# A change to a kernel

A Trainium2 kernel in raw Bass. Each change is traced through the code before it is run; then its result is given, and at the end why.

## The inputs

The reference program's inputs, by name, type and shape:

~~~text
x: float32 [2, 128, 256]
ctx_2048: float32 [2, 2048, 256]
mask_BxS2_bk0: bool [2, 2048]
L0_attn_in_proj_w: float32 [256, 1024]
L0_attn_conv_w: float32 [512, 1, 4]
L0_attn_conv_b: float32 [512]
L0_attn_x_proj_w: float32 [512, 160]
L0_attn_dt_proj_w: float32 [128, 512]
L0_attn_dt_proj_b: float32 [512]
L0_attn_out_proj_w: float32 [512, 256]
L0_attn_A_log: float32 [512, 16]
L0_attn_D_param: float32 [512]
L0_ffn_gate_w: float32 [16, 256]
L0_ffn_w13: float32 [16, 352, 256]
L0_ffn_w2: float32 [16, 256, 176]
L0_ffn_sw13: float32 [704, 256]
L0_ffn_sw2: float32 [256, 352]
~~~

## The kernel

This version passes the check below. Parts that the changes do not touch are left out, as marked.

~~~python
from contextlib import ExitStack
import concourse.bass as bass
from concourse import mybir
F32 = mybir.dt.float32
BF16 = mybir.dt.bfloat16
U8 = mybir.dt.uint8
ALU = mybir.AluOpType
ACT = mybir.ActivationFunctionType
AX = mybir.AxisListType
def build(nc, x, ctx_t, ctx_n, mask, in_w, chan, x_w, dt_w, out_w, gate_w, w13, w2, out):
    P = 128
    B, T, D = x.shape
    KEYS = ctx_n.shape[1]
    KD = D // P
    KB = KEYS // 512
    C = out_w.shape[0]
    CT = C // P
    R = dt_w.shape[0]
    N = (x_w.shape[1] - R) // 2
    TAPS = 4
    E = gate_w.shape[1]
    PAIRS = w13.shape[0]
    I = w13.shape[3] // 2
    TOPK = 6
    HC = [(0, P), (P, P), (2 * P, 2 * I - 2 * P)]
    SCALE = float(D) ** -0.5
    LN_EPS, RMS_EPS = 1e-5, 1e-6
    MASKED = -1e30
    NBC = 2 * N * T // 512
    with ExitStack() as ctx:
# ... lines 31 to 34 left out
        def sem(name):
            return ctx.enter_context(nc.semaphore(name))
        work = psum("work", [P, 4, 512])
        tr_ps = psum("tr_ps", [P, 512])
        xt_ps = psum("xt_ps", [P, 512])
        tok_ps = psum("tok_ps", [P, 512])
        acc_ps = psum("acc_ps", [P, 512])
# ... lines 42 to 47 stand in the diff
        ctx_len = KD * KEYS
        def ctxT_sb(b):
            return big[:, 2 * b * ctx_len:(2 * b + 1) * ctx_len].rearrange("p (c k) -> p c k", c=KD)
        def ctxN_sb(b):
            return big[:, (2 * b + 1) * ctx_len:(2 * b + 2) * ctx_len].rearrange("p (c d) -> p c d", d=D)
        def w13_sb(p):
            n = KD * 4 * I
            return big[:, p * n:(p + 1) * n].rearrange("p (c e i) -> p c e i", c=KD, e=2)
        def w2_off(p):
            return w13_len + (PAIRS - 1 - p) * 3 * D
        def w2_sb(p):
            return big[:, w2_off(p):w2_off(p) + 3 * D].rearrange("p (c d) -> p c d", c=3)
        inw_sb = sb("inw_sb", [P, KD, 2 * C])
        xw_sb = sb("xw_sb", [P, CT, R + 2 * N])
        dtw_sb = sb("dtw_sb", [P, C])
# ... lines 63 to 66 left out
        half_sb = sb("half_sb", [P, CT, TAPS + 1])
        negA_sb = sb("negA_sb", [P, CT, N])
        ones_bf = sb("ones_bf", [1, P], BF16)
        ident = sb("ident", [P, P])
        ident_bf = sb("ident_bf", [P, P], BF16)
        pick = sb("pick", [3 * 2 * N, 2 * N], BF16)
# ... lines 73 to 83 left out
        xT_sb = sb("xT_sb", [P, B, KD, T])
        probs = sb("probs", [P, 2, KEYS])
        p_sb = probs[:, 0, :]
        pT_sb = probs[:, 1, :].rearrange("p (c t) -> p c t", t=T)
        bc0 = sb("bc0", [P, 2 * N * T])
        bc_sb = [bc0[:, :], probs[:, :, :].rearrange("p a k -> p (a k)")]
        mx4 = sb("mx4", [P, B, KB])
# ... lines 91 to 97 left out
        hpad = sb("hpad", [P, CT, T + TAPS - 1])
        cg = sb("cg", [P, CT, T])
        th = sb("th", [P, CT, T])
        thg = sb("thg", [P, CT, T])
        z_sb = sb("z_sb", [P, CT, T])
        u_sb = sb("u_sb", [P, B, CT, T])
# ... lines 104 to 108 left out
        rr = sb("rr", [P, B, 3])
        dtn = sb("dtn", [P, R])
        dtT = sb("dtT", [P, T])
        bcn = sb("bcn", [P, 2, N])
        bcr = sb("bcr", [P, 2, N])
        parts = sb("parts", [P, 3, 2, N], BF16)
        partsT = sb("partsT", [3 * 2 * N, T], BF16)
        dA = sb("dA", [P, 2, N, T])
        st = sb("st", [P, 2, N, T])
        mask_u8 = st[0:1, 0].rearrange("p n t -> p (n t)")[:, 0:B * KEYS // 4].bitcast(U8)
        y_sb = sb("y_sb", [P, T])
# ... lines 120 to 124 left out
        mask_sb = ffn_buf[0:1, 0:B * KEYS // 2].bitcast(BF16)
# ... lines 126 to 136 left out
        cw = sb("cw", [P, B, E + 2])
        ld_x, ld_mask, ld_inw, ld_chan = sem("ld_x"), sem("ld_mask"), sem("ld_inw"), sem("ld_chan")
# ... lines 139 to 156 stand in the diff
                tke_ready tkr_ready cw_ready cw_const sentinel
                gu_ready tg_ready t1_ready hf_ready tr_ready hT_ready w2_done fin_ready""".split():
            s[name] = sem(name)
        bn_done = [sem(f"bn_done{l}") for l in range(3)]
        var_ready = [sem(f"var_ready{l}") for l in range(3)]
        ve_ready = [sem(f"ve_ready{l}") for l in range(3)]
        rstd_ready = [sem(f"rstd_ready{l}") for l in range(3)]
# ... lines 164 to 169 stand in the diff
            def load_ctx(b):
                src = ctx_t[b].rearrange("(c p) k -> p c k", p=P)
                for j in range(KB):
                    sp.dma_start(ctxT_sb(b)[:, :, j * 512:(j + 1) * 512],
                                 src[:, :, j * 512:(j + 1) * 512]).then_inc(ld_ctxT[b][j], 16)
                nat = ctx_n[b].rearrange("(c p) d -> p c d", p=P)
                half = KEYS // P // 2
                for j in range(2):
                    sp.dma_start(ctxN_sb(b)[:, j * half:(j + 1) * half, :],
                                 nat[:, j * half:(j + 1) * half, :]).then_inc(ld_ctxN[b][j], 16)
            sp.dma_start(x_sb[:, :, :], x.rearrange("b t d -> t b d")).then_inc(ld_x, 16)
            sp.dma_start(mask_u8[:, :], mask).then_inc(ld_mask, 16)
            load_ctx(0)
            sp.dma_start(inw_sb[:, :, :], in_w.rearrange("(c p) n -> p c n", p=P)).then_inc(ld_inw, 16)
            sp.dma_start(chan_sb[:, :, :], chan).then_inc(ld_chan, 16)
            sp.dma_start(xw_sb[:, :, :], x_w.rearrange("(c p) n -> p c n", p=P)).then_inc(ld_xw, 16)
            sp.dma_start(dtw_sb[:, :], dt_w).then_inc(ld_dtw, 16)
            load_ctx(1)
# ... lines 188 to 199 stand in the diff
            early2 = [p for p in range(PAIRS) if w2_off(p) >= 4 * ctx_len]
            for p in early:
# ... lines 202 to 204 left out
            sp.wait_ge(s["readout_ready"], 2)
            for p in range(PAIRS):
# ... lines 207 to 215 left out
        def _(pool):
# ... lines 217 to 223 left out
            def rsqrt_var(l, b):
                pool.wait_ge(var_ready[l], b + 1)
                g.tensor_scalar(ve[:, b, l:l + 1], mv[:, b, l, 1:2], LN_EPS, None, ALU.add).then_inc(ve_ready[l], 1)
                pool.wait_ge(ve_ready[l], b + 1)
                g.tensor_tensor(rstd[:, b, l:l + 1], ve[:, b, l:l + 1], neghalf[:, 0:1],
                                ALU.pow).then_inc(rstd_ready[l], 1)
            def rsqrt_rms(b):
                pool.wait_ge(s["ss_ready"], 3 * (b + 1))
                g.tensor_scalar(sse[:, b, :], ss[:, b, :], RMS_EPS, None, ALU.add).then_inc(s["sse_ready"], 1)
                pool.wait_ge(s["sse_ready"], b + 1)
                g.tensor_tensor(rr[:, b, :], sse[:, b, :], neghalf[:, :], ALU.pow).then_inc(s["rr_ready"], 1)
# ... lines 235 to 244 stand in the diff
            rsqrt_var(0, 0)
# ... lines 246 to 260 stand in the diff
            a = nc.scalar
            def xT_copy(l, b):
                act.wait_ge(xT_psum[l], b + 1)
                a.copy(xT_sb[:, b].rearrange("p c t -> p (c t)"), xt_ps[:, 0:D]).then_inc(xT_ready[l], 1)
            def softmax_exp(b):
                act.wait_ge(s["nm_ready"], b + 1)
                for j in range(KB):
                    a.activation(p_sb[:, j * 512:(j + 1) * 512], work[:, j, :], ACT.Exp, bias=nm[:, b:b + 1],
                                 scale=SCALE, accum_out=sum4[:, b, j:j + 1]).then_inc(s["probs_ready"], 1)
# ... lines 270 to 307 stand in the diff
                    act.wait_ge(s["dt_ready"], b + 1)
                if k >= 2:
                    act.wait_ge(s["scan_done"], k - 1)
                for n in range(N):
                    last = a.activation(dA[:, k % 2, n, 1:T], dt_sb[:, b, i, 1:T], ACT.Exp,
                                        scale=negA_sb[:, i, n:n + 1])
                last.then_inc(s["dA_ready"], 1)
            def gate_exp(b):
                act.wait_ge(s["nlg_ready"], b + 1)
                a.activation(ex[:, :], lg_ps, ACT.Exp, bias=nlg[:, b:b + 1],
                             accum_out=exs[:, :]).then_inc(s["ex_ready"], 1)
            def ffn_tanh(b, p):
                for e in range(2):
                    k = 2 * (PAIRS * b + p) + e
# ... lines 322 to 324 left out
                    a.activation(tg[:, k % 4, :], work[:, k % 4, 0:I], ACT.Tanh, scale=0.5).then_inc(s["tg_ready"], 1)
            def hT_copy(b, p):
                k = PAIRS * b + p
                act.wait_ge(s["tr_ready"], k + 1)
                if k >= 2:
                    act.wait_ge(s["w2_done"], k - 1)
                a.copy(hT[:, k % 2, 0:2 * P], tr_ps[:, 0:2 * P]).then_inc(s["hT_ready"], 1)
# ... lines 332 to 366 stand in the diff
            decays(1, 1)
            ffn_tanh(0, 0)
            for p in range(1, PAIRS):
# ... lines 370 to 373 left out
            hT_copy(0, PAIRS - 1)
            xT_copy(2, 1)
# ... lines 376 to 380 left out
            hT_copy(1, PAIRS - 1)
        @block.vector
        def _(dve):
# ... lines 384 to 388 left out
            def ln_apply(l, b, src):
                if l:
                    dve.wait_ge(xT_psum[l - 1], b + 1)
# ... lines 392 to 401 stand in the diff
                v.tensor_scalar(nm[:, b:b + 1], mx[:, b:b + 1], -SCALE, None, ALU.mult).then_inc(s["nm_ready"], 1)
                v.tensor_scalar(valid[:, b:b + 1], mx[:, b:b + 1], 0.1 * MASKED, None,
                                ALU.is_gt).then_inc(s["valid_ready"], 1)
            def pT_copy(b, j):
                dve.wait_ge(s["pT_psum"], KB * b + j + 1)
                v.tensor_copy(probs[:, 1, j * 512:(j + 1) * 512], work[:, j, :]).then_inc(s["pT_dve"], 1)
            def attn_sums(b):
                dve.wait_ge(s["probs_ready"], KB * (b + 1))
                v.reduce_sum(rsum[:, b:b + 1], sum4[:, b, :], AX.X).then_inc(s["sum_done"], 1)
# ... lines 411 to 414 left out
                v.tensor_tensor(rvalid[:, b:b + 1], rinv[:, b:b + 1], valid[:, b:b + 1],
                                ALU.mult).then_inc(s["rvalid_ready"], 1)
            def residual1(b):
                dve.wait_ge(s["readout_ready"], b + 1)
                dve.wait_ge(s["rvalid_ready"], b + 1)
                v.scalar_tensor_tensor(out=x1_sb[:, b, :], in0=ro_ps, scalar=rvalid[:, b:b + 1],
                                       in1=x_sb[:, b, :], op0=ALU.mult, op1=ALU.add).then_inc(s["x1_ready"], 1)
                dve.wait_ge(s["x1_ready"], b + 1)
                ln_stats(1, b, x1_sb[:, b, :])
# ... lines 424 to 452 stand in the diff
                v.tensor_copy(parts[:, 0], bcn[:, :, :]).then_inc(s["part0"], 1)
                dve.wait_ge(s["part0"], b + 1)
                v.tensor_tensor(bcr[:, :, :], bcn[:, :, :], parts[:, 0], ALU.subtract).then_inc(s["rest1"], 1)
                dve.wait_ge(s["rest1"], b + 1)
                v.tensor_copy(parts[:, 1], bcr[:, :, :]).then_inc(s["part1"], 1)
                dve.wait_ge(s["part1"], b + 1)
# ... lines 459 to 479 stand in the diff
                dve.wait_ge(s["q_ready"], b + 1)
                dve.wait_ge(s["ln_ready"], b + 1)
                v.tensor_tensor(dt_sb[:, b], z_sb[:, :, :], th[:, :, :], ALU.add).then_inc(s["dt_ready"], 1)
                dve.wait_ge(s["dt_ready"], b + 1)
                v.tensor_tensor(dtu_sb[:, b], dt_sb[:, b], u_sb[:, b], ALU.mult).then_inc(s["dtu_ready"], 1)
            def scan(b, i):
                k = CT * b + i
                cm = bc_sb[b][:, N * T:2 * N * T]
                flat = st[:, k % 2].rearrange("p n t -> p (n t)")
                dve.wait_ge(s["dA_ready"], k + 1)
                dve.wait_ge(s["dBu_ready"], k + 1)
                v.tensor_tensor_scan(flat, dA[:, k % 2].rearrange("p n t -> p (n t)"), flat, 0.0,
# ... lines 492 to 508 stand in the diff
            def residual2(b):
                dve.wait_ge(s["op_ready"], b + 1)
                v.tensor_tensor(x2_sb[:, b, :], op_ps, x1_sb[:, b, :], ALU.add).then_inc(s["x2_ready"], 1)
# ... lines 512 to 514 left out
            def route(b):
                dve.wait_ge(s["lg_ready"], b + 1)
                v.tensor_reduce(nlg[:, b:b + 1], lg_ps, AX.X, ALU.max, negate=True).then_inc(s["nlg_ready"], 1)
# ... lines 518 to 539 left out
            def ffn_h(b, p):
                if p == 0:
                    dve.wait_ge(s["cw_ready"], b + 1)
                k0 = 2 * (PAIRS * b + p)
                for k in (k0, k0 + 1):
                    dve.wait_ge(s["tg_ready"], k + 1)
                    v.scalar_tensor_tensor(out=tg[:, k % 4, :], in0=tg[:, k % 4, :], scalar=1.0,
                                           in1=work[:, k % 4, 0:I], op0=ALU.add, op1=ALU.mult)\
                        .then_inc(s["t1_ready"], 1)
                if k0 >= 4:
                    dve.wait_ge(s["tr_ready"], k0 // 2 - 1)
                for k in (k0, k0 + 1):
                    e = k - k0
                    dve.wait_ge(s["t1_ready"], k + 1)
                    v.scalar_tensor_tensor(out=h_sb[:, (k0 // 2) % 2, e * I:(e + 1) * I], in0=tg[:, k % 4, :],
                                           scalar=cw[:, b, 2 * p + e:2 * p + e + 1],
                                           in1=work[:, k % 4, I:2 * I], op0=ALU.mult, op1=ALU.mult)\
                        .then_inc(s["hf_ready"], 1)
            def finish(b):
                dve.wait_ge(s["w2_done"], PAIRS * (b + 1))
                v.tensor_tensor(fin_sb[:, b, :], acc_ps[:, b * D:(b + 1) * D], x2_sb[:, b, :],
                                ALU.add).then_inc(s["fin_ready"], 1)
            v.memset(ones_bf[:, :], 1.0).then_inc(s["ones_ready"], 1)
            v.memset(hpad[:, :, 0:TAPS - 1], 0.0).then_inc(s["pads_ready"], 1)
# ... lines 564 to 570 left out
            ln_stats(0, 1, x_sb[:, 1, :])
# ... lines 572 to 579 stand in the diff
            v.tensor_tensor(tmp_pick[:, :], ident[0:3 * Q, 0:Q], ident[0:3 * Q, Q:2 * Q],
                            ALU.add).then_inc(s["pick_half"], 1)
# ... lines 582 to 588 stand in the diff
            dve.wait_ge(ld_chan, 16)
            v.tensor_scalar(half_sb[:, :, :], chan_sb[:, :, 0:TAPS + 1], 0.5, None, ALU.mult)\
                .then_inc(s["half_ready"], 1)
# ... lines 592 to 629 stand in the diff
            residual2(1)
            finish(0)
            route(1)
            for p in range(PAIRS):
                ffn_h(1, p)
            finish(1)
        @block.tensor
        def _(pe):
            t_ = nc.tensor
            def xT(l, b):
                pe.wait_ge(xn_ready[l], b + 1)
                if l == 0 and b == 0:
                    pe.wait_ge(s["ident_ready"], 1)
# ... lines 643 to 720 stand in the diff
                pe.wait_ge(ld_outw, 16)
                for i in range(CT):
                    last = t_.matmul(op_ps, sg_sb[:, b, i, :], outw_sb[:, i, :], start=(i == 0), stop=(i == CT - 1))
                last.then_inc(s["op_ready"], 1)
            def router(b):
                xT(2, b)
                pe.wait_ge(xT_ready[2], b + 1)
                pe.wait_ge(ld_gw, 16)
# ... lines 729 to 747 stand in the diff
                    pe.wait_ge(s["hT_ready"], 2 * k)
# ... lines 749 to 756 stand in the diff
                    last = t_.matmul(acc_ps[:, b * D:(b + 1) * D], hT[0:m, k % 2, c * P:(c + 1) * P],
# ... lines 758 to 780 stand in the diff
    import concourse.bacc as bacc
    from concourse.bass_utils import run_bass_kernel_spmd as run
    a = {k: np.asarray(v) for k, v in inputs.items()}
    C = a["L0_attn_out_proj_w"].shape[0]
# ... lines 785 to 788 left out
    E, I2, D = a["L0_ffn_w13"].shape
    I = I2 // 2
    sw13 = a["L0_ffn_sw13"].reshape(2, 2, I, D).transpose(1, 0, 2, 3).reshape(2, I2, D)
    w13 = np.concatenate([a["L0_ffn_w13"], sw13], axis=0).reshape(-1, 2, I2, D).transpose(0, 3, 1, 2)
# ... lines 793 to 807 left out
~~~

## The check

Each version is built for the chip and then run in the instruction-level simulator with its race detector on. The run must end, and the outputs must be finite and agree with the reference within bounds. A version can fail by a data race, a semaphore race, a deadlock, NaN or inf, wrong values, a read of memory that it has not written, or a refusal by the build. The simulator fills memory that was never written with NaN and refuses most reads of bytes that still belong to an earlier tile. The race detector takes semaphore waits and drains, with what follows from them, as order. Queue order serves between TensorE's matmuls and transposes, except in the row-tile case below; on another engine it does not order a compute instruction's write after an earlier compute instruction's read, whatever the distance. It also counts as data races, when nothing orders them, two engines on one PSUM bank and 32-partition quadrant, reads included; two matmuls from different row tiles of one tiling mode into one bank and quadrant; and two Pool instructions in which different Q7 cores both read or both write the same 16 partitions, the cores being counted from each operand's start partition. A wait on an engine's compute instruction covers its earlier compute instructions. Most reads of SBUF or PSUM bytes last written under another tensor's name are refused, padding included.

## Change 1, to the kernel above

~~~diff
--- before.py
+++ after.py
@@ -42,6 +42,13 @@
         ro_ps = tok_ps[:, 0:D]
         op_ps = tok_ps[:, D:2 * D]
         lg_ps = xt_ps[:, 256:256 + E]
+        xp_ps = xt_ps[:, D:D + R + 2 * N]
+        h_ps = acc_ps
+        z_ps = acc_ps
+        gate_ps = tr_ps
+        dtT_ps = tr_ps[:, 0:T]
+        partsT_ps = tr_ps[0:6 * N, T:T + T // 2].bitcast(BF16)
+        bc_ps = [tr_ps, acc_ps]
         w13_len = PAIRS * KD * 4 * I
         w2_len = PAIRS * 3 * D
         big = sb("big", [P, w13_len + w2_len])
@@ -139,18 +146,17 @@
         ld_xw, ld_dtw, ld_outw, ld_gw = sem("ld_xw"), sem("ld_dtw"), sem("ld_outw"), sem("ld_gw")
         ld_ctxT = [[sem(f"ld_ctxT{b}{j}") for j in range(KB)] for b in range(B)]
         ld_ctxN = [[sem(f"ld_ctxN{b}{j}") for j in range(2)] for b in range(B)]
-        ld_w13 = [sem(f"ld_w13_{p}") for p in range(PAIRS)]
-        ld_w2 = [sem(f"ld_w2_{p}") for p in range(PAIRS)]
+        ld_ffn = [sem(f"ld_ffn{p}") for p in range(PAIRS)]
         stored = sem("stored")
         s = {}
         for name in """zeroed ident_ready ident_bf_ready pick_half pick_ready mask_ready ones_ready consts_ready
                 half_ready A_exp A_ready pads_ready dA0_ready
                 scores_ready max4_done max_done nm_ready valid_ready probs_ready pT_psum pT_act pT_dve
                 readout_ready sum_done rinv_done rvalid_ready x1_ready
-                h_ready gate_ready hpad_ready tap_act tap_done tanh_h u_ready tanh_g sg_ready
+                h_ready gate_ready hpad_ready tap0_done tap_done tanh_h u_ready tanh_g sg_ready
                 xp_ready ss_ready sse_ready rr_ready dtn_ready bcn_ready part0 rest1 part1 part2
                 dtT_psum dtT_ready partsT_psum partsT_ready z_psum z_ready abs_ready e_ready w_ready nc_ready
-                ln_ready q_ready dt_ready dtu_ready bc_psum bcB_ready bcC_ready
+                ln_ready q_ready dt_ready dtu_ready bc_psum bc_even bc_odd y_psum
                 dA_ready dBu_ready scan_done mulC_done y_ready y2_ready yg_ready
                 op_ready x2_ready
                 lg_ready nlg_ready ex_ready exr_ready sc_ready v8_ready v8s_ready tks_ready rep_ready chosen_ready
@@ -164,6 +170,16 @@
         xn_ready = [sem(f"xn_ready{l}") for l in range(3)]
         xT_psum = [sem(f"xT_psum{l}") for l in range(3)]
         xT_ready = [sem(f"xT_ready{l}") for l in range(3)]
+        on_pe = [True] * CT + [False] * CT
+        def state_used(eng, k):
+            if on_pe[k]:
+                eng.wait_ge(s["y_psum"], sum(on_pe[:k + 1]))
+            else:
+                eng.wait_ge(s["y_ready"], k + 1 - sum(on_pe[:k + 1]))
+        def bc_copied(eng, b, n):
+            eng.wait_ge(s["bc_even"], NBC // 2 * b + (n + 1) // 2)
+            if n > 1:
+                eng.wait_ge(s["bc_odd"], NBC // 2 * b + n // 2)
         block = ctx.enter_context(nc.Block())
         @block.sync
         def _(sp):
@@ -188,12 +204,12 @@
             sp.dma_start(outw_sb[:, :, :], out_w.rearrange("(c p) n -> p c n", p=P)).then_inc(ld_outw, 16)
             sp.dma_start(gw_sb[:, :, :], gate_w.rearrange("(c p) n -> p c n", p=P)).then_inc(ld_gw, 16)
             def load_w13(p):
-                sp.dma_start(w13_sb(p), w13[p].rearrange("(c k) e i -> k c e i", k=P)).then_inc(ld_w13[p], 16)
+                sp.dma_start(w13_sb(p), w13[p].rearrange("(c k) e i -> k c e i", k=P)).then_inc(ld_ffn[p], 16)
             def load_w2(p):
                 rows = w2[p * 2 * I:(p + 1) * 2 * I, :]
                 sp.dma_start(w2_sb(p)[:, 0:2, :],
-                             rows[0:2 * P, :].rearrange("(c k) d -> k c d", k=P)).then_inc(ld_w2[p], 16)
-                sp.dma_start(w2_sb(p)[0:HC[2][1], 2, :], rows[2 * P:2 * I, :]).then_inc(ld_w2[p], 16)
+                             rows[0:2 * P, :].rearrange("(c k) d -> k c d", k=P)).then_inc(ld_ffn[p], 16)
+                sp.dma_start(w2_sb(p)[0:HC[2][1], 2, :], rows[2 * P:2 * I, :]).then_inc(ld_ffn[p], 16)
             sp.wait_ge(s["readout_ready"], 1)
             n13 = KD * 4 * I
             early = [p for p in range(PAIRS) if (p + 1) * n13 <= 2 * ctx_len]
@@ -235,10 +251,10 @@
             def inputs(b, i):
                 if i == 0:
                     pool.wait_ge(s["dtu_ready"], b + 1)
-                    pool.wait_ge(s["bcB_ready"], NBC // 2 * (b + 1))
+                    bc_copied(pool, b, NBC // 2)
                 k = CT * b + i
                 if k >= 2:
-                    pool.wait_ge(s["y_ready"], k - 1)
+                    state_used(pool, k - 2)
                 bm = bc_sb[b][:, 0:N * T].rearrange("p (n t) -> p n t", n=N)
                 g.tensor_tensor(st[:, k % 2], bm, dtu_sb[:, b, i:i + 1, :].to_broadcast([P, N, T]),
                                 ALU.mult).then_inc(s["dBu_ready"], 1)
@@ -246,15 +262,17 @@
             rsqrt_var(0, 1)
             rsqrt_var(1, 0)
             rsqrt_rms(0)
+            rsqrt_var(1, 1)
             inputs(0, 0)
             inputs(0, 1)
+            rsqrt_rms(1)
             inputs(0, 2)
-            rsqrt_var(1, 1)
             inputs(0, 3)
-            rsqrt_rms(1)
+            inputs(1, 0)
+            inputs(1, 1)
             rsqrt_var(2, 0)
-            for i in range(CT):
-                inputs(1, i)
+            inputs(1, 2)
+            inputs(1, 3)
             rsqrt_var(2, 1)
         @block.scalar
         def _(act):
@@ -270,38 +288,35 @@
             def pT_copy(b, j):
                 act.wait_ge(s["pT_psum"], KB * b + j + 1)
                 a.copy(probs[:, 1, j * 512:(j + 1) * 512], work[:, j, :]).then_inc(s["pT_act"], 1)
-            def front(b):
-                act.wait_ge(s["hpad_ready"], b + 1)
-                act.wait_ge(s["half_ready"], 1)
-                for i in range(CT):
-                    a.activation(cg[:, i, :], hpad[:, i, TAPS - 1:], ACT.Identity,
-                                 scale=half_sb[:, i, TAPS - 1:TAPS],
-                                 bias=half_sb[:, i, TAPS:TAPS + 1]).then_inc(s["tap_act"], 1)
+            def gate_tanh(b):
+                if b:
+                    act.wait_ge(s["dt_ready"], b)
                 act.wait_ge(s["gate_ready"], b + 1)
-                a.activation(thg[:, :, :].rearrange("p c t -> p (c t)"), work[:, 1, :], ACT.Tanh,
+                a.activation(thg[:, :, :].rearrange("p c t -> p (c t)"), gate_ps[:, :], ACT.Tanh,
                              scale=0.5).then_inc(s["tanh_g"], 1)
+            def conv_tanh(b):
                 act.wait_ge(s["tap_done"], (TAPS - 1) * CT * (b + 1))
                 a.activation(th[:, :, :], cg[:, :, :], ACT.Tanh).then_inc(s["tanh_h"], 1)
             def squares(b):
                 act.wait_ge(s["xp_ready"], b + 1)
                 for k, (lo, n) in enumerate([(0, R), (R, N), (R + N, N)]):
-                    a.activation(z_sb[:, 0, 0:n], work[:, 2, lo:lo + n], ACT.Square, scale=float(n) ** -0.5,
+                    a.activation(z_sb[:, k, 0:n], xp_ps[:, lo:lo + n], ACT.Square, scale=float(n) ** -0.5,
                                  accum_out=ss[:, b, k:k + 1]).then_inc(s["ss_ready"], 1)
-                    act.wait_ge(s["ss_ready"], 3 * b + k + 1)
             def dt_side(b):
                 act.wait_ge(s["dtT_psum"], b + 1)
-                a.copy(dtT[:, :], work[:, 2, 256:256 + T]).then_inc(s["dtT_ready"], 1)
-            def softplus(b):
+                a.copy(dtT[:, :], dtT_ps).then_inc(s["dtT_ready"], 1)
+            def softplus_exp(b):
                 act.wait_ge(s["z_ready"], b + 1)
                 a.activation(th[:, :, :], z_sb[:, :, :], ACT.Abs).then_inc(s["abs_ready"], 1)
                 act.wait_ge(s["abs_ready"], b + 1)
                 a.activation(thg[:, :, :], th[:, :, :], ACT.Exp, scale=-1.0).then_inc(s["e_ready"], 1)
+            def softplus_ln(b):
                 act.wait_ge(s["w_ready"], b + 1)
                 a.activation(th[:, :, :], cg[:, :, :], ACT.Ln).then_inc(s["ln_ready"], 1)
-            def c_copy(b, j):
-                act.wait_ge(s["bc_psum"], NBC * b + NBC // 2 + j + 1)
-                lo = (NBC // 2 + j) * 512
-                a.copy(bc_sb[b][:, lo:lo + 512], work[:, j, :]).then_inc(s["bcC_ready"], 1)
+            def bc_copy(b, j):
+                act.wait_ge(s["bc_psum"], NBC * b + j + 1)
+                a.copy(bc_sb[b][:, j * 512:(j + 1) * 512], bc_ps[j % 2][:, :])\
+                    .then_inc(s["bc_odd" if j % 2 else "bc_even"], 1)
             def decays(b, i):
                 k = CT * b + i
                 if i == 0:
@@ -332,35 +347,40 @@
                 m = HC[2][1]
                 a.copy(hT[0:m, k % 2, 2 * P:3 * P], tr_ps[0:m, 2 * P:3 * P]).then_inc(s["hT_ready"], 1)
             xT_copy(0, 0)
+            xT_copy(0, 1)
             softmax_exp(0)
             pT_copy(0, 0)
             pT_copy(0, 2)
             act.wait_ge(ld_chan, 16)
             a.activation(negA_sb[:, :, :], chan_sb[:, :, TAPS + 3:NCH], ACT.Exp).then_inc(s["A_exp"], 1)
             xT_copy(1, 0)
-            front(0)
+            gate_tanh(0)
+            conv_tanh(0)
+            softmax_exp(1)
             squares(0)
             dt_side(0)
-            softplus(0)
+            softplus_exp(0)
+            pT_copy(1, 0)
+            for j in (1, 3, 5):
+                bc_copy(0, j)
+            softplus_ln(0)
+            bc_copy(0, 7)
+            pT_copy(1, 2)
             act.wait_ge(s["A_ready"], 1)
             act.wait_ge(s["dA0_ready"], 2)
             decays(0, 0)
-            for j in range(4):
-                c_copy(0, j)
-            xT_copy(0, 1)
+            xT_copy(1, 1)
+            gate_tanh(1)
             decays(0, 1)
-            softmax_exp(1)
-            pT_copy(1, 0)
-            pT_copy(1, 2)
-            xT_copy(1, 1)
-            front(1)
+            conv_tanh(1)
             squares(1)
+            dt_side(1)
             decays(0, 2)
-            dt_side(1)
-            softplus(1)
+            softplus_exp(1)
+            softplus_ln(1)
+            for j in range(NBC):
+                bc_copy(1, j)
             decays(0, 3)
-            for j in range(4):
-                c_copy(1, j)
             decays(1, 0)
             xT_copy(2, 0)
             gate_exp(0)
@@ -392,10 +412,10 @@
                 dve.wait_ge(rstd_ready[l], b + 1)
                 v.tensor_scalar(xn_sb[:, b, :], src, mv[:, b, l, 0:1], rstd[:, b, l:l + 1],
                                 ALU.subtract, ALU.mult).then_inc(xn_ready[l], 1)
-            def score_max(b):
-                for j in range(KB):
-                    dve.wait_ge(s["scores_ready"], KB * b + j + 1)
-                    v.reduce_max(mx4[:, b, j:j + 1], work[:, j, :], AX.X).then_inc(s["max4_done"], 1)
+            def bank_max(b, j):
+                dve.wait_ge(s["scores_ready"], KB * b + j + 1)
+                v.reduce_max(mx4[:, b, j:j + 1], work[:, j, :], AX.X).then_inc(s["max4_done"], 1)
+            def row_max(b):
                 dve.wait_ge(s["max4_done"], KB * (b + 1))
                 v.reduce_max(mx[:, b:b + 1], mx4[:, b, :], AX.X).then_inc(s["max_done"], 1)
                 dve.wait_ge(s["max_done"], b + 1)
@@ -424,29 +444,33 @@
                 ln_apply(1, b, x1_sb[:, b, :])
             def conv(b):
                 dve.wait_ge(s["h_ready"], b + 1)
-                v.tensor_copy(hpad[:, :, TAPS - 1:], work[:, 0, :].rearrange("p (c t) -> p c t", c=CT))\
+                v.tensor_copy(hpad[:, :, TAPS - 1:], h_ps[:, :].rearrange("p (c t) -> p c t", c=CT))\
                     .then_inc(s["hpad_ready"], 1)
                 dve.wait_ge(s["hpad_ready"], b + 1)
-                dve.wait_ge(s["tap_act"], CT * (b + 1))
+                for i in range(CT):
+                    v.tensor_scalar(cg[:, i, :], hpad[:, i, TAPS - 1:], half_sb[:, i, TAPS - 1:TAPS],
+                                    half_sb[:, i, TAPS:TAPS + 1], ALU.mult, ALU.add).then_inc(s["tap0_done"], 1)
                 for k in range(TAPS - 1):
                     for i in range(CT):
                         if k:
                             dve.wait_ge(s["tap_done"], CT * ((TAPS - 1) * b + k - 1) + i + 1)
+                        else:
+                            dve.wait_ge(s["tap0_done"], CT * b + i + 1)
                         v.scalar_tensor_tensor(out=cg[:, i, :], in0=hpad[:, i, k:k + T],
                                                scalar=half_sb[:, i, k:k + 1], in1=cg[:, i, :],
                                                op0=ALU.mult, op1=ALU.add).then_inc(s["tap_done"], 1)
                 dve.wait_ge(s["tanh_g"], b + 1)
                 v.scalar_tensor_tensor(out=sg_sb[:, b].rearrange("p c t -> p (c t)"),
                                        in0=thg[:, :, :].rearrange("p c t -> p (c t)"), scalar=1.0,
-                                       in1=work[:, 1, :], op0=ALU.add, op1=ALU.mult).then_inc(s["sg_ready"], 1)
+                                       in1=gate_ps[:, :], op0=ALU.add, op1=ALU.mult).then_inc(s["sg_ready"], 1)
                 dve.wait_ge(s["tanh_h"], b + 1)
                 v.scalar_tensor_tensor(out=u_sb[:, b], in0=th[:, :, :], scalar=1.0, in1=cg[:, :, :],
                                        op0=ALU.add, op1=ALU.mult).then_inc(s["u_ready"], 1)
             def normed(b):
                 dve.wait_ge(s["rr_ready"], b + 1)
-                v.tensor_scalar(dtn[:, :], work[:, 2, 0:R], rr[:, b, 0:1], None, ALU.mult)\
+                v.tensor_scalar(dtn[:, :], xp_ps[:, 0:R], rr[:, b, 0:1], None, ALU.mult)\
                     .then_inc(s["dtn_ready"], 1)
-                v.tensor_tensor(bcn[:, :, :], work[:, 2, R:R + 2 * N].rearrange("p (a n) -> p a n", a=2),
+                v.tensor_tensor(bcn[:, :, :], xp_ps[:, R:R + 2 * N].rearrange("p (a n) -> p a n", a=2),
                                 rr[:, b, 1:3].unsqueeze(2).to_broadcast([P, 2, N]),
                                 ALU.mult).then_inc(s["bcn_ready"], 1)
                 dve.wait_ge(s["bcn_ready"], b + 1)
@@ -459,21 +483,23 @@
                 v.tensor_tensor(parts[:, 2], bcr[:, :, :], parts[:, 1], ALU.subtract).then_inc(s["part2"], 1)
             def partsT_copy(b):
                 dve.wait_ge(s["partsT_psum"], b + 1)
-                v.tensor_copy(partsT[:, :], tr_ps[0:6 * N, 0:T // 2].bitcast(BF16)).then_inc(s["partsT_ready"], 1)
+                v.tensor_copy(partsT[:, :], partsT_ps).then_inc(s["partsT_ready"], 1)
             def dt_bias(b):
                 dve.wait_ge(s["z_psum"], b + 1)
-                v.tensor_tensor(z_sb[:, :, :], work[:, 3, :].rearrange("p (c t) -> p c t", c=CT),
+                v.tensor_tensor(z_sb[:, :, :], z_ps[:, :].rearrange("p (c t) -> p c t", c=CT),
                                 chan_sb[:, :, TAPS + 1:TAPS + 2].to_broadcast([P, CT, T]),
                                 ALU.add).then_inc(s["z_ready"], 1)
-            def b_copy(b, j):
+            def bc_copy(b, j):
                 dve.wait_ge(s["bc_psum"], NBC * b + j + 1)
-                v.tensor_copy(bc_sb[b][:, j * 512:(j + 1) * 512], work[:, j, :]).then_inc(s["bcB_ready"], 1)
-            def softplus(b):
+                v.tensor_copy(bc_sb[b][:, j * 512:(j + 1) * 512], bc_ps[j % 2][:, :])\
+                    .then_inc(s["bc_odd" if j % 2 else "bc_even"], 1)
+            def softplus_w(b):
                 dve.wait_ge(s["e_ready"], b + 1)
                 v.tensor_scalar(cg[:, :, :], thg[:, :, :], 1.0, None, ALU.add).then_inc(s["w_ready"], 1)
                 dve.wait_ge(s["w_ready"], b + 1)
                 v.scalar_tensor_tensor(out=thg[:, :, :], in0=cg[:, :, :], scalar=-1.0, in1=thg[:, :, :],
                                        op0=ALU.add, op1=ALU.subtract).then_inc(s["nc_ready"], 1)
+            def softplus_sum(b):
                 dve.wait_ge(s["nc_ready"], b + 1)
                 v.scalar_tensor_tensor(out=z_sb[:, :, :], in0=z_sb[:, :, :], scalar=0.0, in1=thg[:, :, :],
                                        op0=ALU.max, op1=ALU.subtract).then_inc(s["q_ready"], 1)
@@ -492,17 +518,21 @@
                                      ALU.mult, ALU.add).then_inc(s["scan_done"], 1)
                 dve.wait_ge(s["scan_done"], k + 1)
                 if i == 0:
-                    dve.wait_ge(s["bcC_ready"], NBC // 2 * (b + 1))
+                    bc_copied(dve, b, NBC)
                 v.tensor_tensor(flat, flat, cm, ALU.mult).then_inc(s["mulC_done"], 1)
-                dve.wait_ge(s["mulC_done"], k + 1)
-                if k:
+                if not on_pe[k]:
+                    dve.wait_ge(s["mulC_done"], k + 1)
                     dve.wait_ge(s["y2_ready"], k)
-                v.reduce_sum(y_sb[:, :], st[:, k % 2].rearrange("p n t -> p t n"), AX.X).then_inc(s["y_ready"], 1)
-                dve.wait_ge(s["y_ready"], k + 1)
+                    v.reduce_sum(y_sb[:, :], st[:, k % 2].rearrange("p n t -> p t n"), AX.X)\
+                        .then_inc(s["y_ready"], 1)
+            def gated(b, i):
+                k = CT * b + i
+                state_used(dve, k)
                 if k:
                     dve.wait_ge(s["yg_ready"], k)
                 v.scalar_tensor_tensor(out=y2_sb[:, :], in0=u_sb[:, b, i], scalar=chan_sb[:, i, TAPS + 2:TAPS + 3],
-                                       in1=y_sb[:, :], op0=ALU.mult, op1=ALU.add).then_inc(s["y2_ready"], 1)
+                                       in1=work[:, i, 0:T] if on_pe[k] else y_sb[:, :],
+                                       op0=ALU.mult, op1=ALU.add).then_inc(s["y2_ready"], 1)
                 dve.wait_ge(s["y2_ready"], k + 1)
                 v.scalar_tensor_tensor(out=sg_sb[:, b, i], in0=y2_sb[:, :], scalar=0.5, in1=sg_sb[:, b, i],
                                        op0=ALU.mult, op1=ALU.mult).then_inc(s["yg_ready"], 1)
@@ -572,8 +602,9 @@
             ln_apply(0, 0, x_sb[:, 0, :])
             ln_apply(0, 1, x_sb[:, 1, :])
             dve.wait_ge(ld_mask, 16)
-            v.tensor_scalar(mask_sb[:, :], mask_u8[:, :], 1.0, -MASKED, ALU.subtract, ALU.mult)\
-                .then_inc(s["mask_ready"], 1)
+            for b in range(B):
+                v.tensor_scalar(mask_sb[:, b * KEYS:(b + 1) * KEYS], mask_u8[:, b * KEYS:(b + 1) * KEYS],
+                                1.0, -MASKED, ALU.subtract, ALU.mult).then_inc(s["mask_ready"], 1)
             dve.wait_ge(s["ident_ready"], 1)
             v.tensor_copy(ident_bf[:, :], ident[:, :]).then_inc(s["ident_bf_ready"], 1)
             Q = 2 * N
@@ -582,7 +613,9 @@
             dve.wait_ge(s["pick_half"], 1)
             v.tensor_tensor(pick[:, :], tmp_pick[:, :], ident[0:3 * Q, 2 * Q:3 * Q],
                             ALU.add).then_inc(s["pick_ready"], 1)
-            score_max(0)
+            for j in range(KB):
+                bank_max(0, j)
+            row_max(0)
             pT_copy(0, 1)
             pT_copy(0, 3)
             attn_sums(0)
@@ -592,38 +625,49 @@
             dve.wait_ge(s["A_exp"], 1)
             v.tensor_scalar(negA_sb[:, :, :], negA_sb[:, :, :], -1.0, None, ALU.mult).then_inc(s["A_ready"], 1)
             residual1(0)
+            bank_max(1, 0)
+            bank_max(1, 1)
             dve.wait_ge(s["half_ready"], 1)
             dve.wait_ge(s["pads_ready"], 1)
             conv(0)
+            bank_max(1, 2)
+            bank_max(1, 3)
+            row_max(1)
             normed(0)
             partsT_copy(0)
             dt_bias(0)
-            for j in range(4):
-                b_copy(0, j)
-            softplus(0)
-            scan(0, 0)
-            score_max(1)
-            scan(0, 1)
             pT_copy(1, 1)
+            bc_copy(0, 0)
+            softplus_w(0)
+            bc_copy(0, 2)
+            softplus_sum(0)
+            bc_copy(0, 4)
+            bc_copy(0, 6)
             pT_copy(1, 3)
             attn_sums(1)
             residual1(1)
+            scan(0, 0)
             conv(1)
+            gated(0, 0)
             normed(1)
             partsT_copy(1)
+            scan(0, 1)
+            dt_bias(1)
+            softplus_w(1)
+            softplus_sum(1)
+            gated(0, 1)
             scan(0, 2)
-            dt_bias(1)
-            for j in range(4):
-                b_copy(1, j)
-            softplus(1)
+            gated(0, 2)
             scan(0, 3)
+            gated(0, 3)
             residual2(0)
             dve.wait_ge(s["sentinel"], 2)
             dve.wait_ge(s["cw_const"], 1)
             route(0)
             for i in range(CT):
+                ffn_h(0, 2 * i)
                 scan(1, i)
-                ffn_h(0, 2 * i)
+                gated(1, i)
                 ffn_h(0, 2 * i + 1)
             for p in range(2 * CT, PAIRS):
                 ffn_h(0, p)
@@ -643,78 +687,95 @@
                 for c in range(KD):
                     last = t_.transpose(xt_ps[:, c * P:(c + 1) * P], xn_sb[:, b, c * P:(c + 1) * P], ident[:, :])
                 last.then_inc(xT_psum[l], 1)
-            def attention(b):
-                xT(0, b)
-                pe.wait_ge(xT_ready[0], b + 1)
-                pe.wait_ge(s["mask_ready"], 1)
-                pe.wait_ge(s["ones_ready"], 1)
+            def scores(b, j):
+                if j == 0:
+                    pe.wait_ge(xT_ready[0], b + 1)
                 if b:
-                    pe.wait_ge(s["bcC_ready"], NBC // 2 * b)
-                for j in range(KB):
-                    pe.wait_ge(ld_ctxT[b][j], 16)
-                    for c in range(KD):
-                        t_.matmul(work[:, j, :], xT_sb[:, b, c, :], ctxT_sb(b)[:, c, j * 512:(j + 1) * 512],
-                                  start=(c == 0), stop=False)
-                    lo = b * KEYS + j * 512
-                    t_.matmul(work[:, j, :], ones_bf[:, :], mask_sb[:, lo:lo + 512],
-                              start=False, stop=True).then_inc(s["scores_ready"], 1)
-                for j in range(KB):
-                    pe.wait_ge(s["probs_ready"], KB * b + j + 1)
-                    for c in range(4):
-                        lo = j * 512 + c * P
-                        last = t_.transpose(work[:, j, c * P:(c + 1) * P], p_sb[:, lo:lo + P], ident[:, :])
-                    last.then_inc(s["pT_psum"], 1)
-                for j in range(KB):
-                    pe.wait_ge(s["pT_dve" if j % 2 else "pT_act"], KB // 2 * b + j // 2 + 1)
-                    pe.wait_ge(ld_ctxN[b][j // 2], 16)
-                    for c in range(4 * j, 4 * j + 4):
-                        last = t_.matmul(ro_ps, pT_sb[:, c, :], ctxN_sb(b)[:, c, :],
-                                         start=(c == 0), stop=(c == 4 * KB - 1))
-                last.then_inc(s["readout_ready"], 1)
-            def front(b):
+                    pe.wait_ge(s["pT_dve" if j % 2 else "pT_act"], KB // 2 * (b - 1) + j // 2 + 1)
+                pe.wait_ge(ld_ctxT[b][j], 16)
+                for c in range(KD):
+                    t_.matmul(work[:, j, :], xT_sb[:, b, c, :], ctxT_sb(b)[:, c, j * 512:(j + 1) * 512],
+                              start=(c == 0), stop=False)
+                if j == 0:
+                    pe.wait_ge(s["mask_ready"], b + 1)
+                    pe.wait_ge(s["ones_ready"], 1)
+                lo = b * KEYS + j * 512
+                t_.matmul(work[:, j, :], ones_bf[:, :], mask_sb[:, lo:lo + 512],
+                          start=False, stop=True).then_inc(s["scores_ready"], 1)
+            def transposes(b, j):
+                pe.wait_ge(s["probs_ready"], KB * b + j + 1)
+                for c in range(4):
+                    lo = j * 512 + c * P
+                    last = t_.transpose(work[:, j, c * P:(c + 1) * P], p_sb[:, lo:lo + P], ident[:, :])
+                last.then_inc(s["pT_psum"], 1)
+            def readout(b, c0, n):
+                if c0 == 0 and b:
+                    pe.wait_ge(s["x1_ready"], b)
+                for c in range(c0, c0 + n):
+                    j = c // 4
+                    if c % 4 == 0:
+                        pe.wait_ge(s["pT_dve" if j % 2 else "pT_act"], KB // 2 * b + j // 2 + 1)
+                        pe.wait_ge(ld_ctxN[b][j // 2], 16)
+                    last = t_.matmul(ro_ps, pT_sb[:, c, :], ctxN_sb(b)[:, c, :],
+                                     start=(c == 0), stop=(c == 4 * KB - 1))
+                if c0 + n == 4 * KB:
+                    last.then_inc(s["readout_ready"], 1)
+            def in_proj(b):
                 xT(1, b)
                 pe.wait_ge(xT_ready[1], b + 1)
                 pe.wait_ge(ld_inw, 16)
-                for half, ready in ((0, "h_ready"), (1, "gate_ready")):
+                if b:
+                    bc_copied(pe, b - 1, NBC)
+                for half, dst, ready in ((0, h_ps, "h_ready"), (1, gate_ps, "gate_ready")):
                     for i in range(CT):
                         for c in range(KD):
                             lo = half * C + i * P
-                            last = t_.matmul(work[:, half, i * T:(i + 1) * T], inw_sb[:, c, lo:lo + P],
+                            last = t_.matmul(dst[:, i * T:(i + 1) * T], inw_sb[:, c, lo:lo + P],
                                              xT_sb[:, b, c, :], start=(c == 0), stop=(c == KD - 1))
                     last.then_inc(s[ready], 1)
+            def x_proj(b):
                 pe.wait_ge(s["u_ready"], b + 1)
                 pe.wait_ge(ld_xw, 16)
                 for i in range(CT):
-                    last = t_.matmul(work[:, 2, 0:R + 2 * N], u_sb[:, b, i, :], xw_sb[:, i, :],
-                                     start=(i == 0), stop=(i == CT - 1))
+                    last = t_.matmul(xp_ps, u_sb[:, b, i, :], xw_sb[:, i, :], start=(i == 0), stop=(i == CT - 1))
                 last.then_inc(s["xp_ready"], 1)
+            def turn(b):
                 pe.wait_ge(s["dtn_ready"], b + 1)
-                pe.wait_ge(s["bcn_ready"], b + 1)
-                t_.transpose(work[:, 2, 256:256 + T], dtn[:, :], ident[:, :]).then_inc(s["dtT_psum"], 1)
+                pe.wait_ge(s["sg_ready"], b + 1)
+                t_.transpose(dtT_ps, dtn[:, :], ident[:, :]).then_inc(s["dtT_psum"], 1)
                 pe.wait_ge(s["part2"], b + 1)
                 pe.wait_ge(s["ident_bf_ready"], 1)
-                t_.transpose(tr_ps[0:6 * N, 0:T // 2].bitcast(BF16), parts[:, :, :, :].rearrange("p a b n -> p (a b n)"),
+                pe.wait_ge(s["dtT_ready"], b + 1)
+                t_.transpose(partsT_ps, parts[:, :, :, :].rearrange("p a b n -> p (a b n)"),
                              ident_bf[:, :]).then_inc(s["partsT_psum"], 1)
+            def dt_proj(b):
                 pe.wait_ge(s["dtT_ready"], b + 1)
                 pe.wait_ge(ld_dtw, 16)
                 for i in range(CT):
-                    last = t_.matmul(work[:, 3, i * T:(i + 1) * T], dtw_sb[:, i * P:(i + 1) * P], dtT[:, :],
+                    last = t_.matmul(z_ps[:, i * T:(i + 1) * T], dtw_sb[:, i * P:(i + 1) * P], dtT[:, :],
                                      start=True, stop=True)
                 last.then_inc(s["z_psum"], 1)
-                pe.wait_ge(s["partsT_ready"], b + 1)
-                pe.wait_ge(s["pick_ready"], 1)
-                pe.wait_ge(s["sg_ready"], b + 1)
-                for j in range(NBC):
-                    if j == 3:
-                        pe.wait_ge(s["z_ready"], b + 1)
-                    if j >= 4:
-                        pe.wait_ge(s["bcB_ready"], NBC // 2 * b + j - 3)
-                    for q in range(4):
-                        n = 4 * j + q
-                        last = t_.matmul(work[:, j % 4, q * T:(q + 1) * T],
-                                         pick[:, n:n + 1].to_broadcast([3 * 2 * N, P]), partsT[:, :],
-                                         start=True, stop=True)
-                    last.then_inc(s["bc_psum"], 1)
+            def spread(b, j):
+                if j == 0:
+                    pe.wait_ge(s["partsT_ready"], b + 1)
+                    pe.wait_ge(s["pick_ready"], 1)
+                if j == 1:
+                    pe.wait_ge(s["z_ready"], b + 1)
+                if j >= 2:
+                    pe.wait_ge(s["bc_odd" if j % 2 else "bc_even"], NBC // 2 * b + j // 2)
+                for q in range(4):
+                    n = 4 * j + q
+                    last = t_.matmul(bc_ps[j % 2][:, q * T:(q + 1) * T],
+                                     pick[:, n:n + 1].to_broadcast([3 * 2 * N, P]), partsT[:, :],
+                                     start=True, stop=True)
+                last.then_inc(s["bc_psum"], 1)
+            def sum_states(b, i):
+                k = CT * b + i
+                pe.wait_ge(s["mulC_done"], k + 1)
+                for n in range(N):
+                    last = t_.matmul(work[:, i, 0:T], ident[:, :], st[:, k % 2, n, :],
+                                     start=(n == 0), stop=(n == N - 1))
+                last.then_inc(s["y_psum"], 1)
             def out_proj(b):
                 pe.wait_ge(s["yg_ready"], CT * (b + 1))
                 pe.wait_ge(s["x1_ready"], B)
@@ -729,19 +790,19 @@
                 for c in range(KD):
                     last = t_.matmul(lg_ps, xT_sb[:, b, c, :], gw_sb[:, c, :], start=(c == 0), stop=(c == KD - 1))
                 last.then_inc(s["lg_ready"], 1)
-            def gate_up(b, p):
-                pe.wait_ge(ld_w13[p], 16)
-                for e in range(2):
+            def gate_up(b, p, *es):
+                pe.wait_ge(ld_ffn[p], 48)
+                for e in es or range(2):
                     k = 2 * (PAIRS * b + p) + e
                     if k >= 4:
                         pe.wait_ge(s["hf_ready"], k - 3)
                     else:
-                        pe.wait_ge(s["bcC_ready"], NBC // 2 * B)
+                        pe.wait_ge(s["yg_ready"], CT)
                     for c in range(KD):
                         last = t_.matmul(work[:, k % 4, 0:2 * I], xT_sb[:, b, c, :], w13_sb(p)[:, c, e, :],
                                          start=(c == 0), stop=(c == KD - 1))
                     last.then_inc(s["gu_ready"], 1)
-            def down(b, p):
+            def turn_h(b, p):
                 k = PAIRS * b + p
                 pe.wait_ge(s["hf_ready"], 2 * k + 2)
                 if k:
@@ -749,8 +810,10 @@
                 for c, (lo, m) in enumerate(HC):
                     last = t_.transpose(tr_ps[0:m, c * P:c * P + T], h_sb[:, k % 2, lo:lo + m], ident[:, :])
                 last.then_inc(s["tr_ready"], 1)
+            def down(b, p):
+                k = PAIRS * b + p
                 pe.wait_ge(s["hT_ready"], 2 * k + 2)
-                pe.wait_ge(ld_w2[p], 32)
+                pe.wait_ge(ld_ffn[p], 48)
                 if p == 0 and b:
                     pe.wait_ge(s["fin_ready"], b)
                 for c, (lo, m) in enumerate(HC):
@@ -758,23 +821,55 @@
                                      w2_sb(p)[0:m, c, :], start=(p == 0 and c == 0),
                                      stop=(p == PAIRS - 1 and c == 2))
                 last.then_inc(s["w2_done"], 1)
-            attention(0)
-            front(0)
-            attention(1)
-            front(1)
+            xT(0, 0)
+            xT(0, 1)
+            for j in range(KB):
+                scores(0, j)
+            for j in range(KB):
+                transposes(0, j)
+            readout(0, 0, 4 * KB)
+            scores(1, 0)
+            scores(1, 1)
+            in_proj(0)
+            scores(1, 2)
+            scores(1, 3)
+            x_proj(0)
+            turn(0)
+            for j in range(KB):
+                transposes(1, j)
+            dt_proj(0)
+            for j in range(NBC):
+                spread(0, j)
+                readout(1, 2 * j, 2)
+            in_proj(1)
+            sum_states(0, 0)
+            x_proj(1)
+            turn(1)
+            dt_proj(1)
+            sum_states(0, 1)
+            for j in range(NBC):
+                spread(1, j)
+            sum_states(0, 2)
+            sum_states(0, 3)
             out_proj(0)
             router(0)
             gate_up(0, 0)
             for p in range(1, PAIRS):
-                gate_up(0, p)
+                gate_up(0, p, 0)
+                turn_h(0, p - 1)
+                gate_up(0, p, 1)
                 down(0, p - 1)
+            turn_h(0, PAIRS - 1)
             down(0, PAIRS - 1)
             out_proj(1)
             router(1)
             gate_up(1, 0)
             for p in range(1, PAIRS):
-                gate_up(1, p)
+                gate_up(1, p, 0)
+                turn_h(1, p - 1)
+                gate_up(1, p, 1)
                 down(1, p - 1)
+            turn_h(1, PAIRS - 1)
             down(1, PAIRS - 1)
 def kernel(**inputs):
     import numpy as np
~~~

### Trace

1. Hunks in order.
- PSUM views: `xp_ps` in `xt_ps`; `h_ps`/`z_ps`/odd spread in `acc_ps`; `gate_ps`/`dtT_ps`/`partsT_ps`/even spread in `tr_ps`.
- Semaphores: `ld_ffn` merges w13 and w2 loads; `tap0_done`, `bc_even`, `bc_odd`, `y_psum` are new.
- Helpers `on_pe`, `state_used`, `bc_copied`.
- SP: FFN loads increment `ld_ffn[p]`.
- Pool: new waits and order in `inputs`.
- ACT: `front` split, `softplus` split, spread copies by parity, new order, `xT_copy(0, 1)` early.
- DVE: `bank_max`/`row_max`, tap 0 moved to DVE, `gated` split from `scan`, new order.
- PE: attention split into `scores`, `transposes`, `readout`; `sum_states`; `turn_h`; new order, beginning `xT(0, 0)`, `xT(0, 1)`.

2. Sizes. `probs` is [P, 2, KEYS] and serves as a 2*N*T buffer; the old copies ran four per half, so NBC = 8. `work` has four banks and copies run 0 to 3, so KB = 4, KEYS = 2048. `ro_ps` and `op_ps` share a 512-column bank, and `lg_ps` starts at 256, consistent with D = 256 and KD = 2.

3. `ld_ffn[p]`: one w13 load (16) and two w2 loads (16 + 16) give 48. Both `gate_up` and `down` wait for 48, the full sum, so no partial count can pass for a finished load.

4. `tr_ps` reuse. Could `dtT_ps` overwrite the gate while it is read? `turn` waits `sg_ready`, and that DVE instruction itself waited `tanh_g`. The next transpose into the bank waits `dtT_ready`, and `spread` j=0 waits `partsT_ready`. The bank is ordered through these.

5. `acc_ps` reuse. `dt_proj` follows `dtT_ready`, which descends from `dtn_ready`, behind the hpad copy on DVE. `spread` j=1 waits `z_ready`; later odd trips wait `bc_odd`. `in_proj(1)` opens with `bc_copied(pe, 0, 8)`: even ≥ 4, odd ≥ 4. All readers are covered.

6. Scratch in `squares`. The removed per-step wait protected one shared slice; the writes now go to `z_sb[:, k, 0:n]`, k = 0, 1, 2, distinct rows. In batch 1, `gate_tanh(1)` has already waited `dt_ready` ≥ 1, the last reader of `z_sb`, `th` and `thg`. Tap 0 on DVE has its `tap0_done` wait before the accumulate.

7. First PE instructions. `xT(l, b)` as printed consists of `pe.wait_ge(xn_ready[l], b + 1)`, the `ident_ready` wait for l = b = 0, then transposes into `xt_ps[:, c * P:(c + 1) * P]` and `.then_inc(xT_psum[l], 1)`. In the old code `attention(0)` followed it with `pe.wait_ge(xT_ready[0], b + 1)`. That wait now sits in `scores`, with j = 0, after both transposes.
With KD = 2, `xT(0, 0)` writes columns 0 to 255 of `xt_ps`; `xT_psum[0]` becomes 1. ACT then runs `xT_copy(0, 0)`, which reads `xt_ps[:, 0:D]`. PE goes straight to `xT(0, 1)`, which waits only `xn_ready[0]` ≥ 2 and writes the same columns 0 to 255.

8. Does `xn_ready[0]` = 2 imply the ACT read is over? It comes from DVE `ln_apply(0, 1, ...)`, directly after `ln_apply(0, 0, ...)`. For l = 0 that function skips the `xT_psum` wait and waits `rstd_ready[0]` ≥ 2 alone. Pool's `rsqrt_var(0, 1)` directly follows `rsqrt_var(0, 0)` and waits `var_ready[0]`, from `ln_stats(0, 1, ...)`, issued on DVE before `ln_apply(0, 0, ...)`, and so before any transpose can exist. Nothing on that chain follows `xT_copy(0, 0)`, and that copy's own increment, `xT_ready[0]`, is first waited for on PE in `scores(0, 0)`. PE's write and ACT's read of the same PSUM bytes are therefore unordered. The Trainium skill's PSUM page says the hardware does not arbitrate between a TensorE write and a ScalarE read in one bank and quadrant; it is a collision. This is a data race whatever the timing, because no semaphore carries the order.

9. Other uses of `xt_ps`. `x_proj(0)` comes after `in_proj(0)` waited `xT_ready[1]`. `xT(1, 1)` comes after `turn(0)` waited `dtn_ready` and `part2`, which sit behind both DVE reads, and behind `rr_ready`, which descends from `ss_ready`. Only the opening pair is exposed.

10. Interleaved `spread(0, j)` and `readout(1, 2 * j, 2)`. Trip j=0: c = 0 needs `pT_act` ≥ 3, from ACT `pT_copy(1, 0)`, issued before the spread copies. Trip j=2: c = 4 needs `pT_dve` ≥ 3, from DVE `pT_copy(1, 1)`, issued before `bc_copy(0, 0)`. Trip j=4: after `spread(0, 4)`, `bc_psum` is 5; c = 8 gives bank 2, needing `pT_act` ≥ 2 + 1 + 1 = 4. The fourth increment is ACT `pT_copy(1, 2)`.
ACT's order is `pT_copy(1, 0)`, `bc_copy(0, 1)`, `bc_copy(0, 3)`, `bc_copy(0, 5)`, `softplus_ln(0)`, `bc_copy(0, 7)`, `pT_copy(1, 2)`. `bc_copy(0, 5)` waits `bc_psum` ≥ 6, which needs `spread(0, 5)`, queued on PE behind the blocked readout. PE waits on ACT and ACT on PE: a cycle, independent of timing.

11. Remaining places. Batch 1's spread copies overwrite `probs`, but `bc_psum` ≥ 9 lies behind all of `readout(1)` on PE. `sum_states` writes `work` banks after the batch 1 pT copies, whose completion `readout(1)` waited on. `gate_up` waits `yg_ready` ≥ CT, after DVE's last reads of those banks for batch 0.

12. Weighing. Two faults stand, both independent of timing. The unordered pair on `xt_ps` is reached in the first PE instructions, and a detector working from semaphore order reports it whichever access lands first. The cycle at `spread`/`readout` trip 4 comes much later in the run. The forecast is a data race on `xt_ps` between `xT(0, 1)` and `xT_copy(0, 0)`; a hang is the alternative if the stop is reported ahead of the race.

Verdict before the run: it fails with a data race (chance of passing: 2 in 100).

### Result

The version failed with a data race.

~~~text
PsumBankConflict: PSUM bank conflict (core 0): PE WRITE(xt_ps) and the earlier Activation READ(xt_ps) both use PSUM bank 5, partitions 0-31, and nothing orders them: the earlier instruction is Activation instruction #1 and engine PE is only synchronized with Activation instructions through #0.
Prior Instruction I-170 : ACT TensorCopy wait:S[xT_psum0]>=1 out=[dt.float32@xT_sb_set:[[512, 128], [1, 256]]] in=[dt.float32@xt_ps_set:[[512, 128], [1, 256]]]  update:S[xT_ready0]++1
Current Instruction I-1138 :  PE Matmult wait:S[xn_ready0]>=2 out=[dt.float32@xt_ps_set:[[512, 128], [1, 128]]] in=[dt.float32@ident_set:[[128, 128], [1, 128]], dt.float32@xn_sb_set+256:[[512, 128], [1, 128]]] start_tensor_calc=True stop_tensor_calc=True is_transpose=True tile_size=(128, 128) tile_position=(0, 0) 
~~~

## Trying a fix

Steps 7 and 8 found it: I-170 is `xT_copy(0, 0)`, Activation instruction #1; I-1138 is a transpose of `xT(0, 1)`, bank 5, waiting only `xn_ready0` at 2. PE needs `xT_ready[0]` at 1 first. Step 10's cycle is real too; `pT_copy(1, 2)` must precede the odd copies.

~~~diff
--- before.py
+++ after.py
@@ -362,9 +362,9 @@
             softplus_exp(0)
             pT_copy(1, 0)
+            pT_copy(1, 2)
             for j in (1, 3, 5):
                 bc_copy(0, j)
             softplus_ln(0)
             bc_copy(0, 7)
-            pT_copy(1, 2)
             act.wait_ge(s["A_ready"], 1)
             act.wait_ge(s["dA0_ready"], 2)
@@ -823,4 +823,5 @@
                 last.then_inc(s["w2_done"], 1)
             xT(0, 0)
+            pe.wait_ge(xT_ready[0], 1)
             xT(0, 1)
             for j in range(KB):
~~~

The wait puts PE's second transpose set after ACT's read, and that read needs only `xT_psum[0]` at 1, so no cycle arises. `pT_copy(1, 2)` needs `pT_psum` at 7, which PE reaches before `dt_proj(0)`, so `readout` trip 4 can proceed while `bc_copy(0, 5)` waits. DVE's `pT_copy(1, 3)` is early enough for trip 6. The main risk is a third fault involving left-out lines, such as ACT's batch 1 decays. Chance of passing: 84 in 100.

The patched version passed the check.

The pass confirms both edits together; neither was run alone, step 10's cycle was never reported, and the patched version was not run on a chip. The wait cures the race, giving up only the overlap of `xT(0, 1)` with ACT's copy; it could also stand inside `xT`. The first try's "must precede the odd copies" is too wide: only `bc_copy(0, 5)`, waiting for `bc_psum` at 6, and the later `bc_copy(0, 7)` must follow `pT_copy(1, 2)`.

## Why change 1 failed

The deciding rule is the check's: a write must be ordered after an earlier read on another engine by waits or drains, directly or through a chain of them. Before the change, `attention(0)` waited for `xT_ready[0]` right after `xT(0, 0)`, and `xT(0, 1)` came only in `attention(1)`.

The skill's PSUM page adds that a TensorE write and a ScalarE read in one bank and quadrant at the same time collide, and that such a read mostly returns wrong data. The kernel would be exposed on a chip if the two overlapped, or if the write came before the read (not run).

The trace in hindsight. The forecast was right, by the right cause: steps 7 and 8 found the misplaced `xT_ready[0]` wait and followed `xn_ready[0]` back to DVE and Pool without meeting the copy.

Step 5 says that `in_proj(1)` opens with `bc_copied`. In the code `xT(1, 1)` and the waits for `xT_ready[1]` and `ld_inw` come first, but they write neither `acc_ps` nor `tr_ps`, so the cover holds.

Step 6 has one false detail: `dt_ready` as "the last reader of `z_sb`, `th` and `thg`". That instruction reads `z_sb` and `th`; `thg` is last read by the `q_ready` instruction, which DVE waits for before it, so the closing holds.

Step 10's cycle recounts, but no run showed it: the race stopped the failing version first, and the patched version lacks the cycle, because `pT_copy(1, 2)` now precedes the loop of `bc_copy`.

The message settles the doubt of step 12, whether the race or a hang would be reported first.

To carry over. When a fused PE routine is split and a second transpose into the same PSUM columns is hoisted, check that a wait on the copy out of the first, or on something ordered after that copy, still stands before it on PE; a wait on the new input's semaphore covers that read only if the increment it counts is ordered after the copy.
